# A change to a kernel

A Trainium2 kernel in raw Bass. Each change is traced through the code before it is run; then its result is given, and at the end why.

## The inputs

From the reference program:

~~~python
kernel_name = 'mk_recurrent_d1_jaxref_r8_78caa7'
~~~

The reference program's inputs, by name, type and shape:

~~~text
L0_attn_hidden_states: float32 [2, 1024, 512]
L0_attn_in_proj_w: float32 [10304, 512]
L0_attn_conv_weight: float32 [6144, 4]
L0_attn_conv_bias: float32 [6144]
L0_attn_dt_bias: float32 [64]
L0_attn_A_log: float32 [64]
L0_attn_D: float32 [64]
L0_attn_norm_weight: float32 [4096]
L0_attn_out_proj_w: float32 [512, 4096]
L0_ffn_lora_A: float32 [8, 16, 512]
L0_ffn_lora_B: float32 [8, 512, 16]
L0_ffn_W: float32 [512, 512]
L0_ffn_bias: float32 [512]
L0_ffn_lora_weights: float32 [8]
~~~

## The kernel

This version passes the check below. Parts that the changes do not touch are left out, as marked.

~~~python
from contextlib import ExitStack
import concourse.bass as bass
from concourse import mybir
F32 = mybir.dt.float32
F32R = mybir.dt.float32r
ALU = mybir.AluOpType
ACT = mybir.ActivationFunctionType
P = 128
BATCH, SEQ, DM = 2, 1024, 512
HEADS, HD, NS, GROUPS, TAPS = 64, 64, 128, 8, 4
INNER = HEADS * HD
GC = INNER // GROUPS
GH = HEADS // GROUPS
CONV = INNER + 2 * GROUPS * NS
KT = DM // P
XT = GC // P
MT = XT + 2
BLK = 512
NCH = SEQ // P
CPB = BLK // P
NBLK = SEQ // BLK
LORA_N, LORA_R = 8, 16
LORA_SCALE = 32 / 16
EPS = 1e-5
A_LOG_MAX = 88.7
EXP_ZERO = -200.0
NB = GROUPS * NBLK * BATCH
N = NB * CPB
TOK = BATCH * NCH
DRAIN = 2
CONV_AT, GATE_AT = 14, 20
STEPS = GATE_AT + CPB + 2
TURN = N // 2 - NCH + 1
TAIL = N - CPB
SCALED_DTX = N - 8
SCALED_XW = N - 8
AHEAD = (N - 1, N - 3, N - 2)
class Waits:
    def __init__(self, engine):
        self.engine, self.passed = engine, {}
    def wait_ge(self, sem, n):
        if n > self.passed.get(sem.name, 0):
            self.passed[sem.name] = n
            self.engine.wait_ge(sem, n)
def batch(i):
    return i // (NCH * GROUPS)
def group(i):
    return i // NCH
def inner(i):
    return (NCH - 1) * (i // NCH) + min(i % NCH, NCH - 2) + 1
def later(i):
    return (NCH - 1) * (i // NCH) + i % NCH
def gated(i):
    return range(i + CPB - 1, min(i + CPB, N)) if i > 0 else ()
def linear_at(s):
    return s - 4 if 0 <= s - 4 < TOK else None
def decayed(i):
    return (NCH - 2) * (i // NCH) + min(i % NCH, NCH - 3) + 1
def tile_order(nb):
    return (1, 0, 3, 2, 5, 4) if nb == NB // 2 else tuple(range(MT))
def conv_no(nb, m):
    return nb * MT + tile_order(nb).index(m)
def conv_early(i):
    nb, r = i // CPB + 1, i % CPB
    return nb * MT + 2 * r - 1 if r and nb < NB else None
def conv_late(i):
    nb, r = i // CPB + 1, i % CPB
    return nb * MT + 2 * r if r < CPB - 1 and nb < NB else None
def taps_done(k):
    return (TAPS - 1) * (k + 1)
def tile_of(k):
    nb, at = divmod(k, MT)
    m = tile_order(nb)[at]
    g, blk = nb // NBLK % GROUPS, nb % NBLK
    return nb, m, blk, g * MT + m
def finished(i):
    u = i - DRAIN
    return u // (NCH * GROUPS) * NCH + u % NCH if u >= 0 and group(u) % GROUPS == GROUPS - 1 else None
def apart(f):
    return f >= NCH and f % 2 == 1
def on_vector(f):
    return f >= TOK - CPB - 1
def landings(f):
    return sum(apart(k) == apart(f) for k in range(f + 1))
def heads_bc(ap, n=HD):
    return ap.unsqueeze(2).to_broadcast([P, GH, n])
def by_head(ap):
    return ap.rearrange("p (h c) -> p h c", h=GH)
def build(nc, hidden, w_in_t, conv_w, conv_b, dt_bias, a_log, d_skip, norm_w, w_out_t,
          lora_a, lora_b_t, w_ffn_t, ffn_bias, lora_w, out):
    ctx = ExitStack()
    with ctx:
        def sb(name, shape, dt=F32):
            return ctx.enter_context(nc.sbuf_tensor(name, shape, dt))
        def sem(name):
            return ctx.enter_context(nc.semaphore("s_" + name))
        decays_d = nc.dram_tensor("decays_d", [BATCH, NCH, HEADS, P], F32).ap()
        totals_d = nc.dram_tensor("totals_d", [BATCH, NCH, HEADS], F32).ap()
        prefix_d = nc.dram_tensor("prefix_d", [P, NCH, P], F32).ap()
        rows_d = nc.dram_tensor("rows_d", [BATCH, NCH, HEADS, P], F32).ap()
        ffn_d = nc.dram_tensor("ffn_d", [BATCH, NCH, P, DM], F32).ap()
        xn_d = nc.dram_tensor("xn_d", [2, NCH, P, KT, P], F32).ap()
        normw_sb = sb("normw_sb", [P, INNER // P])
        dskip_sb = sb("dskip_sb", [P, INNER // P])
        mean_var = sb("mean_var", [P, NCH, 2])
        stats = sb("stats", [P, 2, 6])
        xn_hi = sb("xn_hi", [P, KT, SEQ], F32R)
        xn_lo = sb("xn_lo", [P, KT, SEQ], F32R)
        out_sum = sb("out_sum", [P, NCH, DM])
        wconv_hi = sb("wconv_hi", [P, KT, MT * P], F32R)
        wconv_lo = sb("wconv_lo", [P, KT, MT * P], F32R)
        wgate_hi = sb("wgate_hi", [P, KT, GC], F32R)
        wgate_lo = sb("wgate_lo", [P, KT, GC], F32R)
        wout_hi = sb("wout_hi", [P, XT, DM], F32R)
        wout_lo = sb("wout_lo", [P, XT, DM], F32R)
        stage = [sb(f"stage{i}", [P, KT * GC]) for i in range(2)]
        xc = [sb(f"xc{i}", [P, MT, BLK]) for i in range(2)]
        decay = [sb(f"decay{i}", [P, GH * P]) for i in range(3)]
        dtx = [sb(f"dtx{i}", [P, GC]) for i in range(2)]
        skip = sb("skip", [P, GC])
        xw = sb("xw", [P, GC])
        b_tok = sb("b_tok", [P, NS])
        square = sb("square", [P, GC])
        square_sum = sb("square_sum", [P, P])
        sgate = sb("sgate", [P, CPB, CPB, P])
        cpre = [sb(f"cpre{i}", [P, GH, P]) for i in range(2)]
        ynt_hi = sb("ynt_hi", [P, XT, P], F32R)
        ynt_lo = sb("ynt_lo", [P, XT, P], F32R)
        state = [sb(f"state{i}", [NS, GC]) for i in range(2)]
        prefix_dt = sb("prefix_dt", [P, NCH, P])
        total_bc = sb("total_bc", [P, NCH * HEADS])
        io = sb("io", [P, DM])
        x_again = sb("x_again", [P, DM])
        eye8 = sb("eye8", [P, GH, P])
        tails = sb("tails", [P, MT, TAPS - 1])
        edge = sb("edge", [P, MT, TAPS - 1])
        edge_in = sb("edge_in", [P, MT, TAPS - 1])
        last = [sb(f"last{i}", [P, GH, 1]) for i in range(3)]
        ones = sb("ones", [P, 1])
        convw_sb = sb("convw_sb", [P, CONV // P, TAPS])
        convb_sb = sb("convb_sb", [P, CONV // P, 1])
        dtb_sb = sb("dtb_sb", [P, 1])
        nega_sb = sb("nega_sb", [P, 1])
        loraw_sb = sb("loraw_sb", [P, 1])
        rstd = sb("rstd", [P, NCH])
        mean_square = sb("mean_square", [P, 2])
        rstd_col = sb("rstd_col", [P, 2])
        half = sb("half", [P, 1])
        eps = sb("eps", [P, 1])
        eye = eye8[:, 0, :]
        def bank(name):
            return ctx.enter_context(nc.psum_tensor(name, [P, 512], F32))
        ps_conv = [bank(f"ps_conv{i}") for i in range(2)]
        turned_x, ps_g = bank("turned_x"), bank("ps_g")
        ps_gate, ps_out, ps_y, ps_s = bank("ps_gate"), bank("ps_out"), bank("ps_y"), bank("ps_s")
        turned = [turned_x, ps_g]
        S = {name: sem(name) for name in """
            lora_par par eye loraw lora_b stat mv var half rstd norm turn_x hi lo
            wffn landed_ffn landed_dt mm_ffn ffn_wl ffn_wh ffn_lo biased ffn_copy ffn_act landed_bias ffn_st0 ffn_st1 ffn_st2 ffn_st3
            nega mm_dt z absz e u negc lnu ru cru dt da dexp zero estart dstart pfx mm_pt pt
            st_decays10 st_decays11 st_decays00 st_decays01 st_totals10 st_totals11 st_totals00 st_totals01
            st_prefix0 st_prefix1 landed_totals0 landed_totals1
            landed_stage0 landed_stage1 scaled hi_dt lo_dt hi_cx lo_cx hi_cbc lo_cbc hi_gate lo_gate
            hi_out lo_out
            mm_conv tap0 tail edge_in edge_sum taps silu
            landed_decay0 landed_decay1 landed_decay2 landed_ahead0 landed_ahead1 landed_ahead2 scan_ahead last_ahead
# ... lines 167 to 192 left out
        def in_cols(a, n):
            return w_in_t[:, a:a + n].rearrange("(t p) c -> p t c", p=P)
        def staged(at, cols):
            return stage[at][:, 0:KT * cols].rearrange("p (t c) -> p t c", t=KT)
        def token(t):
            return 1 - t // NCH, t % NCH
# ... lines 199 to 201 left out
        def gate_slot(k):
            return sgate[:, k % CPB, :, :] if k // CPB % 2 == 0 else sgate[:, :, k % CPB, :]
        def gate_bank(k):
            return ps_y if k < CPB and k % 2 == 0 else ps_gate
        def gate_of(m):
            return sgate[:, :, m % CPB, :] if m // CPB % 2 == 0 else sgate[:, m % CPB, :, :]
        def decay_room(i):
            if i in AHEAD:
                at = AHEAD.index(i)
                return stage[1][:, GH * P:] if at == 0 else stage[0][:, (at - 1) * GH * P:at * GH * P]
            return decay[i % 3][:, :]
        def last_room(i):
            return last[AHEAD.index(i)] if i in AHEAD else last[0]
        def decays_landed(i):
            return (landed_ahead[AHEAD.index(i)], 16) if i in AHEAD else (landed_decay[i % 3], 16 * (i // 3 + 1))
        def lasts(i):
            return (S["last_ahead"], AHEAD.index(i)) if i in AHEAD else (S["last"], inner(i))
        def scanned(i):
            return (S["scan_ahead"], AHEAD.index(i) + 1) if i in AHEAD else (S["scan"], i + 1)
        def y_bank(m):
            return ps_gate if m >= TAIL and (m - TAIL) % 2 == 0 else ps_y
        def last_rooms(f):
            if apart(f):
                return stage[1][:, 0:DM], stage[1][:, DM:2 * DM], S["landed_io_apart"]
            return io[:, :], x_again[:, :], S["landed_io"]
        def turns(ps):
            return ps[:, :].rearrange("p (t c) -> p t c", t=KT)
        def chunk_cols(c):
            return slice(c * P, (c + 1) * P)
        def block_cols(c):
            return chunk_cols(c % CPB)
        RATES = [(1, 0), (1, 1), (0, 0), (0, 1)]
        def rate_rooms(q):
            b, j = RATES[q]
            if j == 0:
                return [decay[1][:, 0:BLK], decay[1][:, BLK:], decay[2][:, 0:BLK], decay[2][:, BLK:]]
            if b == 0:
                return [out_sum[:, c, :] for c in range(CPB, NCH)]
            return [io[:, :], x_again[:, :], prefix_dt[:, CPB:, :].rearrange("p c i -> p (c i)"), square[:, :]]
        def rate_part(s):
            return [(q, s - at) for q, at in ((0, 4), (1, 9), (2, 13), (3, 17)) if 0 <= s - at < 7]
        def part_of(q, n):
            rest = (3, 3, 6, 5)[q]
            return n if n < rest else n - 1 if rest < n < 7 else None
        block = ctx.enter_context(nc.Block())
        @block.sync
        def _(e):
            w = Waits(e)
            def norm_fetch(t):
                b, c = token(t)
                if t >= NCH:
                    w.wait_ge(S["turn_x"], t - NCH + 1)
                e.dma_start(out_sum[:, c, :], hidden[b, c * P:(c + 1) * P, :]).then_inc(landed_x[c], 16)
            def rate_store(q):
                b, j = RATES[q]
                es = rate_rooms(q)[1]
                w.wait_ge(S["estart"], q + 1)
                e.dma_start(decays_d[b, j * CPB:(j + 1) * CPB].rearrange("c h i -> h c i"),
                            es[0:HEADS, :].rearrange("h (c i) -> h c i", i=P)).then_inc(st_decays[b, j], 16)
# ... lines 261 to 278 left out
            def rate(q, part):
                if part == 4:
                    rate_store(q)
                if part == 5:
                    rate_totals(q)
            def fetch_conv_x(g):
                at = 0 if g == 0 else 1
                if g > 0:
                    w.wait_ge(S["hi_cbc"], KT * g)
                    w.wait_ge(S["lo_cbc"], KT * g)
                e.dma_start(staged(at, GC), in_cols(INNER + g % GROUPS * GC, GC)).then_inc(landed_stage[at], 16)
            def fetch_conv_bc(g):
                if g > 0:
                    w.wait_ge(S["hi_cx"], KT * (g + 1))
                    w.wait_ge(S["lo_cx"], KT * (g + 1))
                for i in range(2):
                    e.dma_start(staged(1, 2 * NS)[:, :, i * NS:(i + 1) * NS],
                                in_cols(2 * INNER + (i * GROUPS + g % GROUPS) * NS, NS)).then_inc(landed_stage[1], 16)
            def fetch_gate(g):
                if g == 0:
                    w.wait_ge(S["hi_cx"], KT)
                    w.wait_ge(S["lo_cx"], KT)
                else:
                    w.wait_ge(S["hi_out"], XT * g)
                    w.wait_ge(S["lo_out"], XT * g)
                e.dma_start(staged(0, GC), in_cols(g % GROUPS * GC, GC)).then_inc(landed_stage[0], 16)
            def fetch_out(g):
                w.wait_ge(S["hi_gate"], XT * (g + 1))
                w.wait_ge(S["lo_gate"], XT * (g + 1))
                e.dma_start(staged(0, DM), w_out_t[g % GROUPS * GC:(g % GROUPS + 1) * GC, :].rearrange(
                    "(t p) c -> p t c", p=P)).then_inc(landed_stage[0], 16)
# ... lines 310 to 329 left out
            def fetch_rows(i):
                b, c, k, g = batch(i), i % NCH, later(i) - 1, group(i) % GROUPS
                w.wait_ge(S["mm_in"], i - 1)
                w.wait_ge(st_rows[b, c // CPB], 16)
                e.dma_start(cpre[k % 2][:, :, :].rearrange("p h i -> p (h i)"),
                            rows_d[b, c, g * GH:(g + 1) * GH, :].rearrange("h i -> (h i)").partition_broadcast(P)
                            ).then_inc(landed_rows[k % 2], 16)
            def keep_normed(c):
                w.wait_ge(S["hi"], c + 1)
                w.wait_ge(S["lo"], c + 1)
                w.wait_ge(st_xn[c % CPB], 32 if c >= CPB else 0)
                for part, xn in enumerate((xn_hi, xn_lo)):
                    e.dma_start(xn_d[part, c], xn[:, :, chunk_cols(c)].bitcast(F32)).then_inc(st_xn[c % CPB], 16)
            def fetch_normed(c):
                w.wait_ge(S["mm_gate"], N // 2 - NCH + (c // CPB + 1) * CPB)
                w.wait_ge(S["mm_conv"], (NB // 2 - NBLK + 1 + c // CPB) * MT)
                w.wait_ge(st_xn[c % CPB], 64)
                for part, xn in enumerate((xn_hi, xn_lo)):
                    e.dma_start(xn[:, :, chunk_cols(c)].bitcast(F32), xn_d[part, c]).then_inc(landed_xn[c // CPB], 16)
            def reload_prefix(i):
                c = i - TURN
                w.wait_ge(S["dtx"], i)
                w.wait_ge(S["last"], inner(i - 1))
                w.wait_ge(S["sdec"], decayed(i - 2))
                w.wait_ge(st_prefix[c // CPB], 16)
                e.dma_start(prefix_dt[:, c, :], prefix_d[:, c, :]).then_inc(landed_prefix[c], 16)
                w.wait_ge(st_totals[1, c // CPB], 16)
                e.dma_start(total_bc[:, c * HEADS:(c + 1) * HEADS],
                            totals_d[1, c].partition_broadcast(P)).then_inc(landed_prefix[c], 16)
            def fetch_last(f):
# ... lines 360 to 372 left out
                for st in ffn_st:
                    w.wait_ge(st, 16 * TOK // CPB)
                factor, addend, landed = last_rooms(f)
                e.dma_start(factor, ffn_d[b, c]).then_inc(landed, 16)
                e.dma_start(addend, hidden[b, c * P:(c + 1) * P, :]).then_inc(landed, 16)
            def store(f):
                b, c = f // NCH, f % NCH
                w.wait_ge(S["fin2"], f + 1)
                w.wait_ge(S["osum"], N if f == TOK - 1 else 0)
                e.dma_start(out[b, c * P:(c + 1) * P, :], out_sum[:, c, :]).then_inc(S["stored"], 16)
            norm_fetch(0)
            norm_fetch(1)
# ... lines 385 to 397 left out
            for s in range(STEPS):
                if 1 <= s <= NCH:
                    norm_fetch(s - 1 + NCH)
                t = linear_at(s - 3)
                if t is not None:
                    b, c = token(t)
                    w.wait_ge(S["biased"], t + 1)
# ... lines 405 to 417 left out
            for i in range(N + DRAIN):
                f = finished(i)
                g, at = divmod(i, NCH)
                left = BATCH * GROUPS - 1 - g
# ... lines 422 to 433 left out
                if i + 1 < N and (i + 1) % NCH:
                    fetch_rows(i + 1)
                if f is not None and f > NCH:
                    fetch_last(f)
                if i > 0 and finished(i - 1) is not None:
                    store(finished(i - 1))
                if f is not None and f <= NCH:
                    fetch_last(f)
                if i < N and left:
# ... lines 443 to 448 left out
                    if at == 6:
                        fetch_out(g + 1)
            store(TOK - 1)
            w.wait_ge(S["stored"], 16 * TOK)
            for b, j in RATES:
                w.wait_ge(st_decays[b, j], 16)
                w.wait_ge(st_totals[b, j], 16)
                w.wait_ge(st_rows[b, j], 16)
            for st in ffn_st:
                w.wait_ge(st, 16 * TOK // CPB)
            for j in range(NBLK):
                w.wait_ge(st_prefix[j], 16)
        @block.scalar
        def _(e):
            w = Waits(e)
            def split_hi(hi, raw, tiles, done):
                for t in tiles:
                    e.activation(hi[:, t, :], raw[:, t, :], ACT.Copy).then_inc(done, 1)
            def split_gate(g, tiles):
                w.wait_ge(landed_stage[0], 32 + 32 * g)
                for t in tiles:
                    w.wait_ge(S["mm_gate"], NCH * g - CPB + t + 1 if g > 0 else 0)
                    e.activation(wgate_hi[:, :, chunk_cols(t)], staged(0, GC)[:, :, chunk_cols(t)],
                                 ACT.Copy).then_inc(S["hi_gate"], 1)
            def split_conv_x(g, tiles):
                if g == 0:
                    w.wait_ge(landed_stage[0], 16)
                else:
                    w.wait_ge(landed_stage[1], 48 * g)
                    w.wait_ge(S["mm_conv"], (2 * g - 1) * MT + XT)
                split_hi(wconv_hi[:, :, 0:GC], staged(0 if g == 0 else 1, GC), tiles, S["hi_cx"])
            def split_conv_bc(g, tiles):
                w.wait_ge(landed_stage[1], 32 + 48 * g)
                if g > 0:
                    w.wait_ge(S["mm_conv"], 2 * g * MT)
                split_hi(wconv_hi[:, :, GC:], staged(1, 2 * NS), tiles, S["hi_cbc"])
            def conv(k):
                nb, m, blk, tile = tile_of(k)
                ps, acc = ps_conv[k % 2], xc[nb % 2][:, m, :]
                tap = convw_sb[:, tile, TAPS - 1:TAPS]
                w.wait_ge(S["mm_conv"], k + 1)
# ... lines 490 to 496 left out
                elif nb == 1:
                    w.wait_ge(S["biased"], TOK)
                else:
                    w.wait_ge(S["mm_in"], CPB * (nb - 1))
                    w.wait_ge(S["skip"], CPB * (nb - 1))
                first = 0
                if blk:
                    first = TAPS - 1
                    w.wait_ge(S["edge_sum"], (TAPS - 1) * (nb // NBLK + 1))
                    for c in range(first):
                        e.activation(acc[:, c:c + 1], ps[:, c:c + 1], ACT.Identity, bias=edge[:, m, c:c + 1], scale=tap)
                e.activation(acc[:, first:], ps[:, first:], ACT.Identity, bias=convb_sb[:, tile, 0:1],
                             scale=tap).then_inc(S["tap0"], 1)
            def silu(k):
                nb, m, blk, tile = tile_of(k)
                w.wait_ge(S["taps"], taps_done(k))
                e.activation(xc[nb % 2][:, m, :], xc[nb % 2][:, m, :], ACT.Silu).then_inc(S["silu"], 1)
            def rate(q, part):
                b, j = RATES[q]
                zs, es, us, ds = rate_rooms(q)
                if part == 0:
# ... lines 518 to 521 left out
                    if q == 3:
                        w.wait_ge(S["turn_x"], TOK)
                    w.wait_ge(S["z"], q)
                    e.activation(zs, ps_out[:, :], ACT.Identity,
# ... lines 526 to 548 left out
            def norm_hi(t):
                b, c = token(t)
                ps = turned[t % 2]
                w.wait_ge(S["turn_x"], t + 1)
                if t >= NCH:
                    w.wait_ge(S["mm_dt"], 1 + c // CPB)
                    w.wait_ge(st_xn[c % CPB], 32 if c < CPB else 64)
                e.activation(xn_hi[:, :, chunk_cols(c)], turns(ps), ACT.Copy).then_inc(S["hi"], 1)
# ... lines 557 to 562 left out
            def gate_silu(k):
                w.wait_ge(S["mm_gate"], k + 1)
                w.wait_ge(S["yg"], k - CPB + 1 if k >= CPB else 0)
                if k < CPB:
                    w.wait_ge(ffn_st[k], 16 * TOK // CPB)
                e.activation(gate_slot(k), turns(gate_bank(k)), ACT.Silu).then_inc(S["sgate"], 1)
            for s in range(STEPS):
                if 1 <= s <= TOK:
                    norm_hi(s - 1)
                if s == 3:
# ... lines 573 to 583 left out
                t = linear_at(s - 1)
                if t is not None:
                    w.wait_ge(S["mm_ffn"], KT + t + 1)
                    w.wait_ge(S["biased"], t - 1)
# ... lines 588 to 609 left out
            for i in range(N + DRAIN):
                m, u = i - 1, i - DRAIN
                g, at = divmod(i, NCH)
                left = BATCH * GROUPS - 1 - g
                if 0 <= m < N and conv_late(m) is not None:
                    conv(conv_late(m))
                if 0 <= m < N and conv_late(m) is not None:
                    silu(conv_late(m))
                if i < N and at == 1:
                    w.wait_ge(S["scaled"], XT * (g + 1))
                    w.wait_ge(S["mm_ffn"], KT + TOK)
                    w.wait_ge(S["mm_out"], NCH * g)
                    split_hi(wout_hi, staged(0, DM), range(XT), S["hi_out"])
# ... lines 623 to 644 left out
                if 0 <= m < N:
# ... lines 646 to 651 left out
                    e.activation(square[:, :], y_bank(m)[:, :], ACT.Square).then_inc(S["square"], 1)
                if SCALED_XW <= i < N - 1:
                    w.wait_ge(S["mm_t"], i + 1)
                    w.wait_ge(*lasts(i))
# ... lines 656 to 659 left out
                    e.activation(xw[:, (GH - 1) * HD:], turned_x[:, (GH - 1) * HD:], ACT.Copy,
                                 scale=last_room(i)[:, GH - 1, 0:1]).then_inc(S["xw"], 1)
                if i < N and conv_early(i) is not None:
                    conv(conv_early(i))
                if 0 <= m < N:
# ... lines 665 to 670 left out
                if i < N:
# ... lines 672 to 681 left out
                                         scale=normw_sb[:, tile:tile + 1]).then_inc(S["scaled"], 1)
                    if at == 2 and left:
                        split_conv_x(g + 1, range(KT))
                    if at == 4 and left:
                        split_conv_bc(g + 1, range(KT))
                    if conv_early(i) is not None:
                        silu(conv_early(i))
                f = finished(i)
                if f is not None:
                    factor, _, landed = last_rooms(f)
                    w.wait_ge(landed, 32 * landings(f))
                    e.activation(factor, factor, ACT.Silu).then_inc(S["ffn_act"], 1)
        @block.vector
        def _(e):
            w = Waits(e)
            def stats_of(t):
                b, c = token(t)
                w.wait_ge(landed_x[c], 16 * (t // NCH + 1))
                e.bn_stats(stats[:, c % 2, :], out_sum[:, c, :]).then_inc(S["stat"], 1)
                w.wait_ge(S["stat"], t + 1)
                w.wait_ge(S["norm"], t - NCH + 1)
                e.bn_aggr(mean_var[:, c, :], stats[:, c % 2, :]).then_inc(S["mv"], 1)
                w.wait_ge(S["mv"], t + 1)
                e.tensor_scalar(rstd[:, c:c + 1], mean_var[:, c, 1:2], EPS, None, ALU.add).then_inc(S["var"], 1)
            def norm_apply(t):
                b, c = token(t)
                buf = out_sum[:, c, :]
                w.wait_ge(S["rstd"], t + 1)
                e.tensor_scalar(buf, buf, mean_var[:, c, 0:1], rstd[:, c:c + 1], ALU.subtract,
                                ALU.mult).then_inc(S["norm"], 1)
            def norm_lo(t):
                b, c = token(t)
                cols = chunk_cols(c)
                ps = turned[t % 2]
                w.wait_ge(S["hi"], t + 1)
                if t >= NCH:
                    w.wait_ge(S["mm_dt"], 1 + c // CPB)
                    w.wait_ge(st_xn[c % CPB], 32 if c < CPB else 64)
                e.tensor_tensor(xn_lo[:, :, cols], turns(ps), xn_hi[:, :, cols].bitcast(F32),
                                ALU.subtract).then_inc(S["lo"], 1)
            def taps(k):
                nb, m, blk, tile = tile_of(k)
                ps, acc = ps_conv[k % 2], xc[nb % 2][:, m, :]
                w.wait_ge(S["tap0"], k + 1)
                for d in range(1, TAPS):
                    w.wait_ge(S["taps"], taps_done(k - 1) + d - 1 if d > 1 else 0)
                    e.scalar_tensor_tensor(acc[:, d:], ps[:, 0:BLK - d], convw_sb[:, tile, TAPS - 1 - d:TAPS - d],
                                           acc[:, d:], ALU.mult, ALU.add).then_inc(S["taps"], 1)
            def rate(q, part):
                b, j = RATES[q]
                zs, es, us, ds = rate_rooms(q)
                heads = slice(0, HEADS)
                def starts(buf):
                    return buf.rearrange("p (c i) -> p c i", i=P)[heads, :, 0:1]
                if part == 1:
                    w.wait_ge(S["z"], q + 1)
                    if q == 2:
                        w.wait_ge(st_decays[1, 0], 16)
                    e.scalar_tensor_tensor(es, zs, -1.0, zs, ALU.mult, ALU.min).then_inc(S["absz"], 1)
                elif part == 2:
                    w.wait_ge(S["e"], q + 1)
                    e.tensor_scalar(us, es, 1.0, None, ALU.add).then_inc(S["u"], 1)
                    w.wait_ge(S["u"], q + 1)
                    e.scalar_tensor_tensor(es, us, -1.0, es, ALU.add, ALU.subtract).then_inc(S["negc"], 1)
                elif part == 3:
                    w.wait_ge(S["ru"], q + 1)
                    e.tensor_tensor(es, es, us, ALU.mult).then_inc(S["cru"], 1)
                    w.wait_ge(S["cru"], q + 1)
                    w.wait_ge(S["lnu"], q + 1)
                    e.tensor_tensor(ds, ds, es, ALU.subtract).then_inc(S["dt"], 1)
                    w.wait_ge(S["dt"], 2 * q + 1)
                    e.scalar_tensor_tensor(ds, zs, 0.0, ds, ALU.max, ALU.add).then_inc(S["dt"], 1)
                    w.wait_ge(S["dt"], 2 * q + 2)
                    w.wait_ge(S["nega"], 3)
                    e.tensor_scalar(us, ds, nega_sb[:, 0:1], EXP_ZERO, ALU.mult, ALU.max).then_inc(S["da"], 1)
                elif part == 4:
                    e.memset(zs, 0.0).then_inc(S["zero"], 1)
                    w.wait_ge(S["dexp"], q + 1)
                    w.wait_ge(S["zero"], q + 1)
                    e.tensor_copy(starts(zs), starts(es)).then_inc(S["dstart"], 1)
                    w.wait_ge(S["dstart"], q + 1)
                    e.memset(starts(es), 0.0).then_inc(S["estart"], 1)
                    w.wait_ge(S["estart"], q + 1)
                    w.wait_ge(S["dstart"], q + 1)
                    e.tensor_tensor_scan(ds[heads, :], es[heads, :], zs[heads, :], 0.0, ALU.mult,
                                         ALU.add).then_inc(S["pfx"], 1)
            for s in range(STEPS):
                if s < TOK:
                    stats_of(s)
                if 1 <= s <= TOK:
                    norm_apply(s - 1)
                if 2 <= s <= TOK + 1:
                    norm_lo(s - 2)
                if s == 1:
                    w.wait_ge(S["lora_par"], 16)
                    e.tensor_scalar(loraw_sb[:, :], loraw_sb[:, :], LORA_SCALE, None, ALU.mult).then_inc(S["loraw"], 1)
                    w.wait_ge(S["wffn"], 32)
                    w.wait_ge(S["loraw"], 1)
                    e.tensor_scalar(lora_bs_sb, lora_b_sb, loraw_sb[:, 0:1], None, ALU.mult).then_inc(S["lora_b"], 1)
                if s == 3:
                    w.wait_ge(S["landed_ffn"], 16)
                    for t in range(KT):
                        w.wait_ge(S["mm_ffn"], t + 1)
                        e.tensor_tensor(ffn_raw[:, t, :], ffn_raw[:, t, :], ps_conv[t % 2][:, :],
                                        ALU.add).then_inc(S["ffn_wl"], 1)
                if s == 4:
                    w.wait_ge(S["par"], 128)
                    e.tensor_scalar(nega_sb[:, :], nega_sb[:, :], A_LOG_MAX, None, ALU.min).then_inc(S["nega"], 1)
                if s == 6:
                    w.wait_ge(S["nega"], 2)
                    e.tensor_scalar(nega_sb[:, :], nega_sb[:, :], -1.0, None, ALU.mult).then_inc(S["nega"], 1)
                for q, n in rate_part(s):
                    if q == 3:
                        rate(q, part_of(q, n))
                if CONV_AT < s <= CONV_AT + MT:
                    taps(s - 1 - CONV_AT)
                for q, n in rate_part(s):
                    if q < 3:
                        rate(q, part_of(q, n))
            def fin(f, sums):
                acc = out_sum[:, f % NCH, :]
                factor, addend, _ = last_rooms(f)
                w.wait_ge(S["osum"], sums)
                w.wait_ge(S["ffn_act"], f + 1)
                e.tensor_tensor(acc, acc, factor, ALU.mult).then_inc(S["fin1"], 1)
                w.wait_ge(S["fin1"], f + 1)
                w.wait_ge(S["fin2"], f)
                e.tensor_tensor(acc, acc, addend, ALU.add).then_inc(S["fin2"], 1)
            def fin_in_place(u, f):
                acc = out_sum[:, f % NCH, :]
                factor, addend, _ = last_rooms(f)
                w.wait_ge(S["osum"], u - NCH + 1)
                e.scalar_tensor_tensor(ps_out[:, :], ps_out[:, :], rstd_col[:, u % 2:u % 2 + 1], acc, ALU.mult,
                                       ALU.add).then_inc(S["osum"], 1)
                w.wait_ge(S["osum"], u + 1)
                w.wait_ge(S["ffn_act"], f + 1)
                e.tensor_tensor(ps_out[:, :], ps_out[:, :], factor, ALU.mult).then_inc(S["fin1"], 1)
                w.wait_ge(S["fin1"], f + 1)
                w.wait_ge(S["fin2"], f)
                e.tensor_tensor(acc, ps_out[:, :], addend, ALU.add).then_inc(S["fin2"], 1)
            def step_sizes(i):
                g = group(i) % GROUPS
                return prefix_dt[:, i % NCH, HEADS + g * GH:HEADS + (g + 1) * GH]
            def scan(i):
                d = decay_room(i)
                w.wait_ge(*decays_landed(i))
                w.wait_ge(S["eye"], 2)
                e.tensor_tensor_scan(d, d, eye8[:, :, :].rearrange("p h i -> p (h i)"), 0.0,
                                     ALU.mult, ALU.add).then_inc(scanned(i)[0], 1)
                if i % NCH < NCH - 1:
                    w.wait_ge(*scanned(i))
                    w.wait_ge(S["xw"], inner(i) - 1 if i <= TAIL else 0)
                    if i in AHEAD:
                        w.wait_ge(landed_prefix[i % NCH], 32)
                    e.tensor_tensor(last_room(i)[:, :, :], by_head(d)[:, :, P - 1:P], step_sizes(i).unsqueeze(2),
                                    ALU.mult).then_inc(lasts(i)[0], 1)
            def mixing_matrix(i):
                u, d = i - DRAIN, decay_room(i)
                w.wait_ge(*scanned(i))
                w.wait_ge(S["mm_g"], i + 1)
                w.wait_ge(S["var2"], u + 1 if u >= 0 else 0)
                if i % NCH < NCH - 1:
                    w.wait_ge(S["b_tok"], inner(i))
                if i < N - 1:
                    w.wait_ge(*lasts(i))
                else:
                    w.wait_ge(S["last"], inner(TAIL))
                e.tensor_tensor(by_head(d), by_head(d), ps_g[:, P:2 * P].unsqueeze(1).to_broadcast([P, GH, P]),
                                ALU.mult).then_inc(S["M"], 1)
            for i in range(N + DRAIN):
                m, u = i - 1, i - DRAIN
                cm = m % NCH
                if 0 <= m < N and conv_late(m) is not None:
                    taps(conv_late(m))
                if i < N:
                    b, c, g = batch(i), i % NCH, group(i) % GROUPS
                    dx, step_size = dtx[i % 2], step_sizes(i)
                    if b == 0:
                        w.wait_ge(S["pt"], 3 + c // CPB)
                        w.wait_ge(landed_totals[c // CPB], 16)
                    else:
                        w.wait_ge(landed_prefix[c], 32)
                    if i < SCALED_DTX:
                        w.wait_ge(S["mm_t"], i + 1)
                        w.wait_ge(S["mm_in"], i - 1)
                        e.tensor_tensor(by_head(dx[:, :]), by_head(turned_x[:, :]), heads_bc(step_size),
                                        ALU.mult).then_inc(S["dtx"], 1)
                    if i <= TAIL:
                        scan(i)
                    if c < NCH - 1 and i < SCALED_XW:
                        w.wait_ge(S["last"], inner(i))
                        w.wait_ge(S["biased"], TOK)
                        w.wait_ge(S["mm_u"], inner(i) - 1)
                        e.tensor_tensor(by_head(xw[:, :]), by_head(turned_x[:, :]),
                                        last[0][:, :, :].to_broadcast([P, GH, HD]), ALU.mult).then_inc(S["xw"], 1)
                if 0 <= m < N:
                    w.wait_ge(S["mm_in"], m + 1)
                    w.wait_ge(S["skip"], m + 1)
                    e.tensor_tensor(y_bank(m)[:, :], y_bank(m)[:, :], skip[:, :], ALU.add).then_inc(S["y"], 1)
                if 0 <= m < N and cm < NCH - 1:
                    new = state[(group(m) + cm) % 2]
                    w.wait_ge(S["mm_u"], inner(m))
                    w.wait_ge(S["sdec"], decayed(m - 1) if m > 0 else 0)
                    if cm > 0:
                        e.tensor_tensor(new[:, :], ps_s[:, :], new[:, :], ALU.add).then_inc(S["state"], 1)
                    else:
                        w.wait_ge(S["mm_in"], m - 1)
                        e.tensor_copy(new[:, :], ps_s[:, :]).then_inc(S["state"], 1)
                if 0 <= m < N:
                    w.wait_ge(S["square"], m + 1)
                    w.wait_ge(S["sgate"], m // CPB * CPB + CPB)
                    e.tensor_tensor(turns(y_bank(m)), turns(y_bank(m)), gate_of(m), ALU.mult).then_inc(S["yg"], 1)
                if TAIL < i < N:
                    mixing_matrix(i)
                if u >= 0:
                    acc, scale = out_sum[:, u % NCH, :], rstd_col[:, u % 2:u % 2 + 1]
                    if u < N - 1:
                        w.wait_ge(S["mm_out"], u + 1)
                        w.wait_ge(S["rstd2"], u + 1)
                    if group(u) % GROUPS == 0:
                        if batch(u) > 0:
                            w.wait_ge(S["stored"], 16 * (u % NCH + 1))
                        e.tensor_scalar(acc, ps_out[:, :], scale, None, ALU.mult).then_inc(S["osum"], 1)
                    elif u == N - 1:
                        factor = last_rooms(TOK - 1)[0]
                        fin(TOK - 1, u - NCH + 1)
                        w.wait_ge(S["mm_out"], u + 1)
                        w.wait_ge(S["rstd2"], u + 1)
                        e.scalar_tensor_tensor(factor, ps_out[:, :], scale, factor, ALU.mult,
                                               ALU.mult).then_inc(S["last_out"], 1)
                        w.wait_ge(S["last_out"], 1)
                        w.wait_ge(S["fin2"], TOK)
                        e.tensor_tensor(acc, acc, factor, ALU.add).then_inc(S["osum"], 1)
                    elif finished(i) is not None and on_vector(finished(i)):
                        fin_in_place(u, finished(i))
                    else:
                        w.wait_ge(S["osum"], u - NCH + 1)
                        e.scalar_tensor_tensor(acc, ps_out[:, :], scale, acc, ALU.mult, ALU.add).then_inc(S["osum"], 1)
                if 0 <= m < N:
                    w.wait_ge(S["hi2"], m + 1)
                    w.wait_ge(S["mm_out"], m)
                    e.tensor_tensor(ynt_lo[:, :, :], turns(y_bank(m)), ynt_hi[:, :, :].bitcast(F32),
                                    ALU.subtract).then_inc(S["lo2"], 1)
                if i < N and conv_early(i) is not None:
                    taps(conv_early(i))
                if i <= TAIL:
                    mixing_matrix(i)
                for k in {TAIL - 4: (N - 1,), TAIL - 2: (N - 3,), TAIL - 1: (N - 2,)}.get(i, ()):
                    scan(k)
        @block.gpsimd
        def _(e):
            w = Waits(e)
            def split_lo(lo, raw, hi, tiles, done):
                for t in tiles:
                    e.tensor_tensor(lo[:, t, :], raw[:, t, :], hi[:, t, :].bitcast(F32), ALU.subtract).then_inc(done, 1)
            def split_gate(g, tiles):
                for t in tiles:
                    cols = chunk_cols(t)
                    w.wait_ge(S["hi_gate"], XT * g + t + 1)
                    e.tensor_tensor(wgate_lo[:, :, cols], staged(0, GC)[:, :, cols], wgate_hi[:, :, cols].bitcast(F32),
                                    ALU.subtract).then_inc(S["lo_gate"], 1)
            def split_conv_x(g, tiles):
                for t in tiles:
                    w.wait_ge(S["hi_cx"], KT * g + t + 1)
                    split_lo(wconv_lo[:, :, 0:GC], staged(0 if g == 0 else 1, GC), wconv_hi[:, :, 0:GC], [t], S["lo_cx"])
            def split_conv_bc(g, tiles):
                for t in tiles:
                    w.wait_ge(S["hi_cbc"], KT * g + t + 1)
                    split_lo(wconv_lo[:, :, GC:], staged(1, 2 * NS), wconv_hi[:, :, GC:], [t], S["lo_cbc"])
            def split_out(g, tiles):
                for t in tiles:
                    w.wait_ge(S["hi_out"], XT * g + t + 1)
                    split_lo(wout_lo, staged(0, DM), wout_hi, [t], S["lo_out"])
            def edges(g):
                tiles = slice(g % GROUPS * MT, (g % GROUPS + 1) * MT)
                w.wait_ge(S["tail"], MT * (g + 1))
                w.wait_ge(S["tap0"], MT * (2 * g + 1))
                w.wait_ge(S["par"], 128)
                for d in range(TAPS - 1, 0, -1):
                    w.wait_ge(S["edge_sum"], (TAPS - 1) * g + TAPS - 1 - d)
                    e.tensor_tensor(edge_in[:, :, 0:d], tails[:, :, TAPS - 1 - d:],
                                    convw_sb[:, tiles, TAPS - 1 - d:TAPS - d].to_broadcast([P, MT, d]),
                                    ALU.mult).then_inc(S["edge_in"], 1)
                    w.wait_ge(S["edge_in"], (TAPS - 1) * g + TAPS - d)
                    before = convb_sb[:, tiles, :].to_broadcast([P, MT, d]) if d == TAPS - 1 else edge[:, :, 0:d]
                    e.tensor_tensor(edge[:, :, 0:d], edge_in[:, :, 0:d], before,
                                    ALU.add).then_inc(S["edge_sum"], 1)
            def norm_rstd(t):
                c = token(t)[1]
                w.wait_ge(S["var"], t + 1)
                w.wait_ge(S["half"], 1)
                e.tensor_tensor(rstd[:, c:c + 1], rstd[:, c:c + 1], half[:, :], ALU.pow).then_inc(S["rstd"], 1)
            def fin_multiply(f):
                b, c = f // NCH, f % NCH
                acc = out_sum[:, c, :]
                factor, _, _ = last_rooms(f)
                w.wait_ge(S["osum"], (b * GROUPS + GROUPS - 1) * NCH + c + 1)
                w.wait_ge(S["ffn_act"], f + 1)
                e.tensor_tensor(acc, acc, factor, ALU.mult).then_inc(S["fin1"], 1)
            def fin_add(f):
                b, c = f // NCH, f % NCH
                acc = out_sum[:, c, :]
                w.wait_ge(S["fin1"], f + 1)
                e.tensor_tensor(acc, acc, last_rooms(f)[1], ALU.add).then_inc(S["fin2"], 1)
            e.memset(eye8[:, :, :], 0.0).then_inc(S["eye"], 1)
            w.wait_ge(S["eye"], 1)
            e.affine_select(out=eye8[:, :, :], in_=eye8[:, :, :], compare_op=ALU.not_equal, fill=1.0, base=0,
                            pattern=[[0, GH], [-1, P]], channel_multiplier=1).then_inc(S["eye"], 1)
            e.memset(ones[:, :], 1.0).then_inc(S["eye"], 1)
            e.memset(half[:, :], -0.5).then_inc(S["half"], 1)
            e.memset(eps[:, :], EPS).then_inc(S["half"], 1)
            for s in range(STEPS):
                if s < TOK:
                    norm_rstd(s)
                if s == 3:
                    for t in range(KT):
                        w.wait_ge(S["hi_dt"], t + 1)
                        e.tensor_tensor(dt_lo[:, t, :], dt_raw[:, t, :], dt_hi[:, t, :].bitcast(F32),
                                        ALU.subtract).then_inc(S["lo_dt"], 1)
                if s in (4, 5):
                    for t in range((s - 4) * 2, (s - 3) * 2):
                        w.wait_ge(S["ffn_wl"], t + 1)
                        w.wait_ge(S["ffn_wh"], t + 1)
                        split_lo(wout_lo, ffn_raw, wout_hi, [t], S["ffn_lo"])
                t = linear_at(s - 2)
                if t is not None:
                    w.wait_ge(S["ffn_copy"], t + 1)
                    w.wait_ge(S["landed_bias"], 16)
                    w.wait_ge(ffn_st[t % CPB], 16 * (t // CPB))
                    e.tensor_tensor(ffn_out[t % CPB], ffn_room[t % 2][:, :], bias_sb, ALU.add).then_inc(S["biased"], 1)
                if 6 <= s < 6 + KT:
                    split_conv_x(0, [s - 6])
                if 10 <= s < 10 + KT:
                    split_conv_bc(0, [s - 10])
                if 17 <= s < 17 + XT:
                    split_gate(0, [s - 17])
            def left_of_state(i):
                k = later(i) - 1
                w.wait_ge(landed_rows[k % 2], 16 * (k // 2 + 1))
                w.wait_ge(S["silu"], conv_no(i // CPB, XT + 1) + 1)
                e.tensor_tensor(cpre[k % 2][:, :, :], cpre[k % 2][:, :, :],
                                xc[i // CPB % 2][:, XT + 1, block_cols(i % NCH)].unsqueeze(1).to_broadcast(
                                    [P, GH, P]), ALU.mult).then_inc(S["cpre"], 1)
            for i in range(N + DRAIN):
                m, u = i - 1, i - DRAIN
                f = finished(i)
                if u >= 0:
                    col = slice(u % 2, u % 2 + 1)
                    w.wait_ge(S["var2"], u + 1)
                    w.wait_ge(S["osum"], u - 1)
                    e.tensor_tensor(rstd_col[:, col], mean_square[:, col], half[:, :], ALU.pow).then_inc(S["rstd2"], 1)
                if i < N:
                    g, at = divmod(i, NCH)
                    left = BATCH * GROUPS - 1 - g
                    if at == 1:
                        split_out(g, range(XT))
                    if at == 3 and left:
                        split_conv_x(g + 1, range(KT))
                    if at == 4 and left:
                        split_gate(g + 1, (0, 1))
                    if at == 5 and left:
                        split_conv_bc(g + 1, range(KT))
                    if at == 6 and left:
                        split_gate(g + 1, (2, 3))
                if i < N and i % NCH > 0:
                    left_of_state(i)
                if 0 <= m < N:
                    bm, cm, gm = batch(m), m % NCH, group(m) % GROUPS
                    w.wait_ge(S["square"], m + 1)
                    e.tensor_tensor(square[:, 0:2 * P], square[:, 0:2 * P], square[:, 2 * P:], ALU.add).then_inc(S["sum1"], 1)
                    w.wait_ge(S["sum1"], m + 1)
                    w.wait_ge(S["mm_ssq"], m)
                    e.tensor_tensor(square_sum[:, :], square[:, 0:P], square[:, P:2 * P], ALU.add).then_inc(S["sum2"], 1)
                    if cm < NCH - 2:
# ... lines 1056 to 1067 left out
                if i < N:
# ... lines 1069 to 1071 left out
                    w.wait_ge(S["y"], i)
                    w.wait_ge(S["biased"], TOK)
                    e.tensor_tensor(turns(skip), xc[nb % 2][:, 0:XT, block_cols(i % NCH)],
                                    dskip_sb[:, gi * XT:(gi + 1) * XT].unsqueeze(2).to_broadcast([P, XT, P]),
                                    ALU.mult).then_inc(S["skip"], 1)
                if i < N and i % NCH == 0:
                    edges(group(i))
                if f is not None and not on_vector(f):
                    fin_multiply(f)
                    fin_add(f)
        @block.tensor
        def _(e):
            w = Waits(e)
            def halves(ps, a, b):
                e.matmul(ps[0:HD, :], a[:, 0:HD], b, start=True, stop=True, skip_group_check=True)
                return e.matmul(ps[HD:, :], a[:, HD:], b, start=True, stop=True, skip_group_check=True)
            def passes(ps, a, b, n, second, third, done):
                (a_hi, a_lo), (b_hi_, b_lo_) = a, b
                for t in range(n):
                    e.matmul(ps, a_hi(t), b_hi_(t), start=t == 0, stop=False)
                second()
                for t in range(n):
                    e.matmul(ps, a_lo(t), b_hi_(t), start=False, stop=False)
                third()
                for t in range(n - 1):
                    e.matmul(ps, a_hi(t), b_lo_(t), start=False, stop=False)
                e.matmul(ps, a_hi(n - 1), b_lo_(n - 1), start=False, stop=True).then_inc(done, 1)
            def xn_cols(cols):
                return lambda t: xn_hi[:, t, cols], lambda t: xn_lo[:, t, cols]
            def weights(hi, lo, cols):
                return lambda t: hi[:, t, cols], lambda t: lo[:, t, cols]
            def turn_x(t):
                b, c = token(t)
                src, ps = out_sum[:, c, :], turned[t % 2]
                w.wait_ge(S["norm"], t + 1)
                w.wait_ge(S["eye"], 2)
                w.wait_ge(S["lo"], t - 1)
                for k in range(KT - 1):
                    e.transpose(ps[:, k * P:(k + 1) * P], src[:, k * P:(k + 1) * P], eye)
                e.transpose(ps[:, (KT - 1) * P:], src[:, (KT - 1) * P:], eye).then_inc(S["turn_x"], 1)
# ... lines 1112 to 1122 left out
                def w_lo_ready():
                    w.wait_ge(S["lo_cx"] if m < XT else S["lo_cbc"], KT * (g + 1))
                def xn_lo_ready():
                    w.wait_ge(S["lo"], ready)
# ... lines 1127 to 1146 left out
            def gate(k):
                t, blk, group_no = k % XT, k // XT % NBLK, k // NCH
                w.wait_ge(S["ffn_copy"], TOK if k > 0 else TOK - 1)
                w.wait_ge(S["sgate"], k if k > CPB else k - 1)
                w.wait_ge(S["hi_gate"], XT * group_no + t + 1)
                w.wait_ge(S["hi"], TOK if k >= XT else NCH + CPB)
                w.wait_ge(S["lo"], TOK if k >= XT else NCH + CPB)
                if k >= N // 2:
                    w.wait_ge(landed_xn[blk], 32 * CPB)
                passes(gate_bank(k)[:, :], weights(wgate_hi, wgate_lo, chunk_cols(t)),
                       xn_cols(slice(blk * BLK, (blk + 1) * BLK)), KT,
                       lambda: w.wait_ge(S["lo_gate"], XT * group_no + t + 1), lambda: None, S["mm_gate"])
            def turn_xc(i):
                nb = i // CPB
                w.wait_ge(S["lo"], TOK - 1)
                w.wait_ge(S["dtx"], i)
                w.wait_ge(S["xw"], inner(i - 1) if i > 0 else 0)
                for t in range(XT):
                    w.wait_ge(S["silu"], conv_no(nb, t) + 1)
                    tr = e.transpose(turned_x[:, t * P:(t + 1) * P], xc[nb % 2][:, t, block_cols(i % NCH)], eye)
                tr.then_inc(S["mm_t"], 1)
            for s in range(STEPS):
                if 1 <= s <= TOK:
                    turn_x(s - 1)
                if s == 2:
# ... lines 1172 to 1183 left out
                t = linear_at(s)
                if t is not None:
                    b, c = token(t)
                    w.wait_ge(S["hi"], t + 1)
# ... lines 1188 to 1198 left out
            def sum_squares(u):
                w.wait_ge(S["eye"], 3)
                w.wait_ge(S["sum2"], u + 1)
                w.wait_ge(S["M"], min(u + DRAIN, N))
                halves(ps_g[:, 2 * P:2 * P + 1], square_sum[:, :], ones[:, :]).then_inc(S["mm_ssq"], 1)
            def yn_lo_ready(u):
                if u == N - 1:
                    sum_squares(u)
                w.wait_ge(S["lo2"], u + 1)
            def output(u):
                gu = group(u)
                w.wait_ge(S["z"], len(RATES))
                w.wait_ge(S["osum"], u)
                f = finished(u + DRAIN - 1)
                if f is not None and on_vector(f):
                    w.wait_ge(S["fin2"], f + 1)
                w.wait_ge(S["hi2"], u + 1)
                w.wait_ge(S["hi_out"], XT * (gu + 1))
                passes(ps_out[:, :], (lambda t: ynt_hi[:, t, :], lambda t: ynt_lo[:, t, :]),
                       weights(wout_hi, wout_lo, slice(0, DM)), XT, lambda: yn_lo_ready(u),
                       lambda: w.wait_ge(S["lo_out"], XT * (gu + 1)), S["mm_out"])
            for i in range(N + DRAIN):
# ... lines 1221 to 1248 left out
                if i < N:
# ... lines 1250 to 1252 left out
                    w.wait_ge(S["M"], i)
                    w.wait_ge(S["lo"], TOK)
                    halves(ps_g[:, P:2 * P], xb[:, XT, cc], xb[:, XT + 1, cc]).then_inc(S["mm_g"], 1)
                if 0 <= u < N - 1:
                    sum_squares(u)
                if i < N and i % NCH < NCH - 1:
                    w.wait_ge(S["silu"], conv_no(i // CPB, XT) + 1)
                    w.wait_ge(S["M"], i)
                    w.wait_ge(S["var2"], u if u >= 0 else 0)
                    w.wait_ge(S["lo"], TOK)
                    e.transpose(ps_g[:, 0:P], xb[:, XT, cc], eye).then_inc(S["mm_bt"], 1)
                if TAIL < i:
                    output(u)
                if i < N and conv_early(i) is not None:
                    conv(conv_early(i))
                for k in gated(i):
                    gate(k)
                late_first = i < N and conv_early(i) is None and conv_late(i) is not None
                if late_first:
                    conv(conv_late(i))
                if i < N and i % NCH < NCH - 1:
# ... lines 1274 to 1277 left out
                    e.matmul(ps_s[:, :], b_tok[:, :], xw[:, :], start=True, stop=True).then_inc(S["mm_u"], 1)
                if i < N and conv_late(i) is not None and not late_first:
                    conv(conv_late(i))
                if i + 1 < N:
                    turn_xc(i + 1)
def kernel(L0_attn_hidden_states, L0_attn_in_proj_w, L0_attn_conv_weight, L0_attn_conv_bias, L0_attn_dt_bias,
# ... lines 1284 to 1289 left out
    def by_group(a):
        x, bc = a[:INNER // P].reshape(GROUPS, XT, P, -1), a[INNER // P:].reshape(2, GROUPS, P, -1).swapaxes(0, 1)
        return lay(np.concatenate([x, bc], axis=1).transpose(2, 0, 1, 3).reshape(P, CONV // P, -1))
# ... lines 1293 to 1309 left out
    args = [nc.dram_tensor(name, a.shape, mybir.dt.from_np(a.dtype), kind="ExternalInput").ap()
            for name, a in arrays.items()]
    out = nc.dram_tensor("out", (BATCH, SEQ, DM), F32, kind="ExternalOutput").ap()
# ... lines 1313 to 1316 left out
~~~

## The check

Each version is built for the chip and then run in the instruction-level simulator with its race detector on. The run must end, and the outputs must be finite and agree with the reference within bounds. A version can fail by a data race, a semaphore race, a deadlock, NaN or inf, wrong values, a read of memory that it has not written, or a refusal by the build. The simulator fills memory that was never written with NaN and refuses most reads of bytes that still belong to an earlier tile. The race detector takes semaphore waits and drains, with what follows from them, as order. Queue order serves between TensorE's matmuls and transposes, except in the row-tile case below; on another engine it does not order a compute instruction's write after an earlier compute instruction's read, whatever the distance. It also counts as data races, when nothing orders them, two engines on one PSUM bank and 32-partition quadrant, reads included; two matmuls from different row tiles of one tiling mode into one bank and quadrant; and two Pool instructions in which different Q7 cores both read or both write the same 16 partitions, the cores being counted from each operand's start partition. A wait on an engine's compute instruction covers its earlier compute instructions. Most reads of SBUF or PSUM bytes last written under another tensor's name are refused, padding included.

## Change 1, to the kernel above

~~~diff
--- before.py
+++ after.py
@@ -33,7 +33,7 @@
 TURN = N // 2 - NCH + 1
 TAIL = N - CPB
 SCALED_DTX = N - 8
-SCALED_XW = N - 8
+SCALED_XW = N - 6
 AHEAD = (N - 1, N - 3, N - 2)
 class Waits:
     def __init__(self, engine):
~~~

### Trace

1. The diff has one hunk: `SCALED_XW` goes from N - 8 to N - 6. With NB = 8·2·2 = 32, N = 128, so it goes from 120 to 122. `SCALED_DTX` stays 120 and TAIL stays 124. Touched are the producer of `xw` at i = 120 and 121, the reads of PSUM bank `turned_x`, `last[0]`, and semaphores `xw`, `last`, `mm_t`, `mm_u`.

2. Who writes `xw` now? The scalar branch is `if SCALED_XW <= i < N - 1`, now i = 122..126. The vector branch is `if c < NCH - 1 and i < SCALED_XW`, now reaching i = 121. 120 % 8 = 0 and 121 % 8 = 1, so both pass the first term. Each chunk still has one producer, and the total of `xw` increments is unchanged. The operands are legal: VectorE reads one PSUM tensor and one SBUF tensor and writes SBUF.

3. Could the count of `xw` race where the increments change engine? Vector's increment for 121 brings it to inner(121) = 7·15+1+1 = 107. Scalar's for 122 stands behind `w.wait_ge(S["mm_t"], i + 1)`, that is 123. `turn_xc(122)` itself waits `S["xw"], inner(i - 1)` = 107. The increments are therefore ordered, and no cycle appears.

4. Is the write of the `xw` buffer safe? At i = 120 vector waits mm_u ≥ inner(120)-1 = 105. The matmul of chunk 118 brings mm_u to 105 (inner(118) = 98+6+1), and 119 has none. At 121 it waits for 106, the matmul of 120. The old contents have been read by then, so this closes. `last[0]` is written by vector in `scan(i)` after xw ≥ inner(i)-1 and read after `w.wait_ge(S["last"], inner(i))`, which closes too.

5. Is the read of `turned_x` ordered after the transposes that fill it? A middle trip, i = 60: vector enters `if i < SCALED_DTX`, waits `w.wait_ge(S["mm_t"], i + 1)` = 61, and makes dtx. The xw operation follows on the same queue under that wait. At i = 119 the same holds with 120.

6. At i = 120, 120 < 120 is false, so the whole dtx branch is skipped, and its mm_t wait with it. Vector then runs `scan(120)` and waits last ≥ 106, biased ≥ 32, mm_u ≥ 105. The scalar branch that used to produce this chunk had its own `w.wait_ge(S["mm_t"], i + 1)`. The vector branch has none.

7. Does some other wait cover `turn_xc(120)`? It is issued at the end of tensor iteration 119. Vector's preceding waits include mm_g ≥ 120 in `mixing_matrix(119)`, issued earlier in iteration 119, and tap0 for conv_early(119) = 30·6+5 = 185, whose matmuls also precede the transpose. mm_u = 105 belongs to iteration 118. At the start of iteration 120, conv_late(119) is None since r = 3. A wait on a compute instruction covers its engine's earlier compute instructions, not the later transpose.

8. Does `scan(120)` bring the order in? It waits landed_decay[0] ≥ 16·41 and eye ≥ 2. `fetch_decays` is left out, so its waits cannot be followed. The landing is that of a DMA into `decay[0]`, and no printed line ties it to mm_t = 121. landed_prefix[0] was filled near i = TURN = 57 and gives nothing.

9. The second trip, i = 121, behaves alike. mm_u ≥ 106 is the matmul of iteration 120, while `turn_xc(121)` comes after it. Vector's tap0 wait for conv_late(120) = 186 rests on a conv that is issued late_first, before that matmul. No wait reaches mm_t = 122. The write and read of `turned_x` are unordered again.

10. What of another reader of the bank? dtx for 120 and 121 is not made by vector. The lines that make it are left out, and GpSimd cannot read PSUM. If ScalarE reads `turned_x` there, its read now stands beside vector's on one bank and quadrant. The Trainium skill's PSUM page says reads against reads by two engines collide too. This is secondary to the printed RAW pair.

11. Do tensor's waits repair it from the other side? `turn_xc(120)` waits dtx ≥ 120 and xw ≥ inner(119) = 105. Both are met before vector's xw(120), so tensor may write the bank while vector reads it. `turn_xc(121)` waits xw ≥ 106, which orders only the following overwrite.

12. Weighing: counts, deadlock and buffer reuse close. The vector read of `turned_x` at i = 120 and 121 has no mm_t wait, since the one it used to lean on ends at `SCALED_DTX`. The forecast is a data race between TensorE's transpose and VectorE's read. Stale values would be its consequence, but the race should be reported first.

Verdict before the run: it fails with a data race (chance of passing: 4 in 100).

### Result

The version failed with a data race.

~~~text
PsumBankConflict: PSUM bank conflict (core 0): DVE READ(turned_x) and the earlier PE WRITE(turned_x) both use PSUM bank 2, partitions 0-31, and nothing orders them: the earlier instruction is PE instruction #8402 and engine DVE is only synchronized with PE instructions through #8386.
Prior Instruction I-22640 :  PE Matmult wait:S[s_silu]>=184 out=[dt.float32@turned_x_set+384:[[512, 128], [1, 128]]] in=[dt.float32@eye8_set:[[1024, 128], [1, 128]], dt.float32@xc0_set+1536:[[3072, 128], [1, 128]]] start_tensor_calc=True stop_tensor_calc=True is_transpose=True tile_size=(128, 128) tile_position=(0, 0)  update:S[s_mm_t]++1
Current Instruction I-9152 : DVE TensorTensor wait:S[s_last]>=106 out=[dt.float32@xw_set:[[512, 128], [1, 512]]] in=[dt.float32@turned_x_set:[[512, 128], [1, 512]], dt.float32@last0_set:[[8, 128], [1, 8], [0, 64]]] op=AluOpType.mult  update:S[s_xw]++1
~~~

## Trying a fix

Step 6 found this fault: DVE's I-9152 is the `xw` product of chunk 120, it waits only `s_last` 106, and `turn_xc(120)` is PE #8402 against #8386 reached. A repair must supply mm_t ≥ i + 1 and also keep apart step 10's likely ScalarE read of `turned_x` for `dtx`, at 120 and 121.

~~~diff
--- before.py
+++ after.py
@@ -621,4 +621,6 @@
                     w.wait_ge(S["mm_out"], NCH * g)
                     split_hi(wout_hi, staged(0, DM), range(XT), S["hi_out"])
+                if SCALED_DTX <= i < SCALED_XW:
+                    w.wait_ge(S["xw"], inner(i))
                 if SCALED_DTX <= i < N:
                     w.wait_ge(S["mm_t"], i + 1)
@@ -870,4 +872,5 @@
                         scan(i)
                     if c < NCH - 1 and i < SCALED_XW:
+                        w.wait_ge(S["mm_t"], i + 1)
                         w.wait_ge(S["last"], inner(i))
                         w.wait_ge(S["biased"], TOK)
~~~

The mm_t wait puts VectorE's reads after `turn_xc(120)` and `turn_xc(121)`. The scalar wait, xw ≥ 106 and then 107, puts a ScalarE `dtx` read of the bank after VectorE's, if it stands later in the iteration, as is likely. It follows the late conv, which VectorE needs first at i = 121, so no printed cycle closes. The left-out place of that read and the waits around it remain the risk. Chance of passing: 80 in 100.

The patched version passed the check.

The run confirms that the two waits together clear the message and that no deadlock or count fault follows; the patched version was not run on a chip. The change is kept. The mm_t wait cures the printed fault. The ScalarE wait rests on a guess at left-out lines, was not tested alone and may be more order than needed: it gives up overlap of ScalarE's later work in iterations 120 and 121 with VectorE's `xw`.

## Why change 1 failed

The deciding rule is the check's own: two engines on one PSUM bank and quadrant need a wait between them, and a wait on an engine's compute instruction covers its earlier compute instructions, never a later one. Before the change VectorE made `xw` only for i < 120, always in a trip where the `dtx` branch had already waited on `mm_t`. ScalarE's branch held its own wait.

A chip would be exposed too. Nothing stops the read from meeting the transpose or from coming before it. The Trainium skill's PSUM page says such an overlap is not arbitrated, raises `PSUM_COLLISION` and mostly gives the reader wrong data. Not run on a chip.

The trace in hindsight. The forecast was right. Step 6 decided it, and step 7 showed that no printed TensorE wait covers `turn_xc(120)`.

One number in step 6 is false: "biased ≥ 32". The line waits for TOK = BATCH·NCH = 2·8 = 16. Nothing rests on it. The last sentence of step 5 is false too: at i = 119, c = 119 % 8 = 7, so `c < NCH - 1` fails and VectorE makes no `xw` there; only the dtx operation stands behind mm_t ≥ 120. Nothing rests on that either.

Step 8 left the landing in `decay[0]` open because `fetch_decays` is left out. The message settles that for i = 120, since VectorE is synchronized only through #8386. The like race at i = 121 in step 9 is likely but not named; the patched version puts the same wait there.

Step 10 guessed at a ScalarE reader beside VectorE, on left-out lines. The context lines of the fix show a ScalarE branch for `SCALED_DTX <= i < N` that waits mm_t ≥ i + 1, which fits such a read, but the read itself is not printed. No message confirms it, and the passing run does not show whether the patched version's ScalarE wait was needed.

To carry over. When a threshold moves work to another engine, list the waits that the receiving branch holds itself. Check whether a neighbouring branch whose wait it borrowed, here the `dtx` branch with `mm_t`, still runs for the moved iterations.
